# A change to a kernel

A Trainium2 kernel in raw Bass. Each change is traced through the code before it is run; then its result is given, and at the end why.

## The inputs

From the reference program:

~~~python
kernel_name = 'mk_seq_postln_d1_jaxref_r4_ed1e14'
~~~

The reference program's inputs, by name, type and shape:

~~~text
L0_attn_x: float32 [8, 512, 256]
L0_attn_Wqkv: float32 [256, 768]
L0_attn_Wout: float32 [256, 256]
L0_ffn_w1_w: float32 [1024, 256]
L0_ffn_w1_s: float32 [1024]
L0_ffn_w2_w: float32 [1024, 256]
L0_ffn_w2_s: float32 [1024]
L0_ffn_h1_w: float32 [1024, 1024]
L0_ffn_h1_s: float32 [1024]
L0_ffn_h2_w: float32 [1024, 1024]
L0_ffn_h2_s: float32 [1024]
L0_ffn_w3_w: float32 [256, 1024]
L0_ffn_w3_s: float32 [256]
~~~

## The kernel

This version passes the check below. Parts that the changes do not touch are left out, as marked.

~~~python
from contextlib import ExitStack
import numpy as np
import concourse.bass as bass
from concourse import mybir
ALU = mybir.AluOpType
ACT = mybir.ActivationFunctionType
AX = mybir.AxisListType
F32 = mybir.dt.float32
F32R = mybir.dt.float32r
U8 = mybir.dt.uint8
P = 128
NB = 8
TB = 512
NT = TB // P
D = 256
KD = D // P
H = 16
HD = D // H
HALF = HD // 2
HID = 1024
KH = HID // P
WINDOW = 128
EPS = 1e-5
MASKED = 3e38
GH = 4
NG = H // GH
STEPS = NG * NT
SLOT = 64
PARTS = 3 * HD
H8 = H // 2
NQK = 3
QK_A = (6 - 16, 12 - 16)
QK_B = (8 - 16, 14 - 16)
V_STEP = (3 - 16, 4 - 16)
HEAD_STEP = (7, 11, 15, 19)
PROJ_STEP = (21, 21)
TURN_STEP = (23, 23)
LOAD_X = 10
SPLIT_X = 17 - 32
LOAD_2, SPLIT_2 = 16, 17
QK_LOAD = (13 - 16, 13 - 16, 3, 4)
QK_STORES = 4 * 16
WHOLE = 2
MOVES = 8
WARM_FIRST, WARM_STEP, WARM_TIGHT = 14, 5, 3
TIGHT = (5, 7)
EARLY = (("P", 0), ("N", 0))
RAMP_LAST = (("V", 1), ("P", 0), ("P", 1), ("N", 0), ("N", 1))
def in_middle(use):
    return use[0] == "N" or use == ("P", NB - 1, 0)
LAG_NORM, LAG_TURN, LAG_WEIGH = 2, 3, 4
NPROB = 3
FFN_AT = 24
STEP_PIECES = 3
UNITS = 24
GLU_UNITS = 16
SILU_STEP = {0: (0, 1), 1: (2, 3), 3: (5,), 4: (6, 7)}
SILU_EARLY = {3: (4,)}
GATE_EARLY = {1: (0,), 4: (4, 5), 5: (6,)}
GATE_LATE = {1: (1,), 2: (2, 3), 5: (7,)}
HIGH_STEP = {1: (0,), 2: (1,), 3: (2, 3), 4: (4, 5), 5: (6,), 6: (7,)}
H1_STEP = (8, 8, 10, 11, 12, 14, 15, 16)
H_FIRST = ((0, 0), (0, 1), (0, 2), (1, 0), (1, 1), (1, 2), (0, 3), (1, 3))
SLOTS = 12
NRING = 3
SLOT_COLS = 4 * 2 * P
SLOT_STEP = (-2, -1, 0, 2, 3, 4, 6, 8, 8, 10, 11, 12)
RAW_STEP = (7, 12, 17) + tuple(FFN_AT + (4 * j - 6) // 3 for j in range(NRING, SLOTS))
STEP_END = FFN_AT + 16 * NB + 1
W3_STEP = 16 * NB + 6
W3_SPLIT = 16 * NB + 22
HALVES = (slice(0, TB // 2), slice(TB // 2, TB))
PAIRS = NB // 2
QK = KH // 2
PRODUCTS = 7
TILES = PRODUCTS * QK
OPENS = (0, 2, 3, 5)
ROWS = 16
NW = 10
NOP = 3
NH2 = 4
LAG_THIRD = 3
LEAD = 8
STEP_K0 = 16 * NB + 17
S_LOAD = 16 * (NB - 1) + 2
W_AHEAD = 9
HALVED = (TILES * PAIRS - QK - 1, TILES * PAIRS - 1)
WO_STEP = 6
def tile_of(u):
    return QK + u if u < QK else 12 + u
def raw_gelus(kappa):
    return [("B12", kappa), ("B21", kappa)] if kappa < 4 else [("B22", kappa - 4)] if kappa < 8 else (
        [("B11", kappa - 24)] if kappa >= 24 else [])
def raw_loads(kappa):
    return [("B22", kappa)] if kappa < 4 else (
        [("B11", kappa - 20), ("B21", kappa - 20)] if 20 <= kappa < 24 else [("B12", kappa - 24)] if kappa >= 24 else [])
def gelu_order():
    order = {}
    for K in range(-4, TILES * PAIRS):
        p, kappa = divmod(K, TILES)
        for name, kk in raw_gelus(kappa):
            pair = p + 1 if kappa >= 24 else p
            if pair < PAIRS:
                order[pair, name, kk] = len(order)
    return order
GELU_NO = gelu_order()
def att_block(T, step):
    b, r = divmod(T - step, STEPS)
    return b if r == 0 and 0 <= b < NB else None
def split_block(T):
    b = att_block(T, SPLIT_X)
    return 2 if T == SPLIT_2 else b if b is not None and b > 2 else None
def proj_block(T, step):
    if att_block(T + 1, step) == NB - 1:
        return NB - 1
    b = att_block(T, step)
    return b if b != NB - 1 else None
def ffn_block(T, step=0):
    return att_block(T, FFN_AT + step)
def misc_uses(T, early):
    uses = []
    for kind, steps in (("A", QK_A), ("B", QK_B), ("V", V_STEP), ("P", PROJ_STEP), ("N", TURN_STEP)):
        for n, step in enumerate(steps):
            b = (proj_block if kind == "P" else att_block)(T, step)
            if b is not None and (b > 0 or step >= 0) and ((kind, n) in EARLY and (kind, b) != ("P", NB - 1)) == early:
                uses.append((kind, b, n))
    return uses
def misc_order():
    order = []
    for T in range(FFN_AT + 16 * NB):
        order += misc_uses(T, True) + misc_uses(T, False)
    return order
MISC = misc_order()
MISC_NO = {use: n for n, use in enumerate(MISC)}
def glu_unit(m, up):
    return 4 * (m // 2) + 2 * up + m % 2
def unit_of(idx):
    if idx < GLU_UNITS:
        return ("U" if idx % 4 >= 2 else "G"), 2 * (idx // 4) + idx % 2
    return "H", idx - GLU_UNITS
def slot_units(j):
    return 4 * (j + 1) if j < 4 else GLU_UNITS + j - 3
def wait_count(eng, sem, count):
    if count > 0:
        eng.wait_ge(sem, count)
def build(nc, x, xT, wqkv, wout, wffn, wh2, w3, s1, s2, sh1, sh2, s3, cos, sin, lower, upper, bias, ident, out):
    x_v = x.rearrange("(b t p) d -> b p t d", b=NB, t=NT)
    out_v = out.rearrange("(b t p) d -> b p t d", b=NB, t=NT)
    with ExitStack() as ctx:
        def scratch(name, shape, dt=F32):
            return nc.dram_tensor(name, shape, dt, kind="Internal").ap()
        w_hi_d = scratch("w_hi_d", (SLOTS, P, SLOT_COLS))
        w_lo_d = scratch("w_lo_d", (SLOTS, P, SLOT_COLS))
        qk_d = scratch("qk_d", (2, 2 * H8, HALF, 3, 2, TB))
        x1_d = scratch("x1_d", (NB, P, NT, D))
        h1_d = scratch("h1_d", (NB, P, KH, TB))
        s_d = scratch("s_d", (2, QK, P, HID))
        wc_d = scratch("wc_d", (TILES, P, 2, TB))
        base = (nc.sbuf_base + 63) // 64 * 64
        cursor = [base]
        def sb(name, shape, dt=F32, at=None):
            size = int(np.prod(shape[1:])) * (1 if dt == U8 else 4)
            if at is None:
                at = cursor[0]
                cursor[0] += (size + 31) // 32 * 32
            return nc.alloc_sbuf_tensor_at(name, shape, dt, offset=at)
        def bank(name):
            return ctx.enter_context(nc.psum_tensor(name, [P, 512], F32))
        def sem(name):
            return ctx.enter_context(nc.semaphore(name))
        s1_s, s2_s, sh1_s, sh2_s = (sb(n, [P, KH]) for n in ("s1_s", "s2_s", "sh1_s", "sh2_s"))
        s3_s = sb("s3_s", [P, D])
        ident_s = sb("ident_s", [P, P])
        neg_half = sb("neg_half", [P, 4])
        s1_half, s12_half = sb("s1_half", [P, KH]), sb("s12_half", [P, KH])
        stats = sb("stats", [P, 4, 6])
        meanvar = sb("meanvar", [P, 4, 2])
        vareps, rstd0, rsq, rstd = (sb(n, [P, 4]) for n in ("vareps", "rstd0", "rsq", "rstd"))
        cstats = sb("cstats", [P, 4, 6])
        cmeanvar = sb("cmeanvar", [P, 4, 2])
        ring_at = cursor[0]
        ring_hi, ring_lo, ring_raw = [], [], []
        for i in range(NRING):
            ring_hi.append(sb(f"ring_hi{i}", [P, SLOT_COLS], F32R))
            ring_raw.append(sb(f"ring_raw{i}", [P, SLOT_COLS], at=cursor[0]))
            ring_lo.append(sb(f"ring_lo{i}", [P, SLOT_COLS], F32R))
        ring_end = cursor[0]
        bx_hi, bx_lo = sb("bx_hi", [P, KD, TB], F32R), sb("bx_lo", [P, KD, TB], F32R)
        zone_h0 = cursor[0]
        h0_hi, h0_lo = sb("h0_hi", [P, KH, TB], F32R), sb("h0_lo", [P, KH, TB], F32R)
        zone_h0_end = cursor[0]
        silu_s = [sb(f"silu_s{i}", [P, TB]) for i in range(2)]
        h0_s = [sb(f"h0_s{i}", [P, TB]) for i in range(2)]
        h1_s = h0_s
        zone_q = cursor[0]
        wq_hi, wq_lo = sb("wq_hi", [P, KD, 3 * D], F32R), sb("wq_lo", [P, KD, 3 * D], F32R)
        cos_s, sin_s = sb("cos_s", [P, TB]), sb("sin_s", [P, TB])
        xT_hi = sb("xT_hi", [P, KD, TB], F32R)
        xT_raw = sb("xT_raw", [P, KD, TB], at=cursor[0])
        xT_lo = sb("xT_lo", [P, KD, TB], F32R)
        rope_p, rope_q = sb("rope_p", [P, 2, TB]), sb("rope_q", [P, 2, TB])
        qk_hi, qk_lo = sb("qk_hi", [P, 2, TB], F32R), sb("qk_lo", [P, 2, TB], F32R)
        zone_slots = cursor[0]
        qk_s = [sb(f"qk_s{i}", [P, 2, 2, TB], F32R) for i in range(NQK)]
        v_s = [sb(f"v_s{i}", [P, NT, H, HD, 2]) for i in range(2)]
        merged_s = [sb(f"merged_s{i}", [P, GH, P]) for i in range(2)]
        prob = [sb(f"prob{i}", [P, GH, P]) for i in range(NPROB)]
        probT = [sb(f"probT{j}", [P, GH, 2 * P]) for j in range(NT)]
        low = [sb(f"low{i}", [P, GH]) for i in range(2)]
        total = [sb(f"total{i}", [P, GH]) for i in range(2)]
        inv = [sb(f"inv{i}", [P, GH]) for i in range(2)]
        head_hi = [sb(f"head_hi{i}", [P, TB], F32R) for i in range(2)]
        head_lo = [sb(f"head_lo{i}", [P, TB], F32R) for i in range(2)]
        attT_hi, attT_lo = sb("attT_hi", [P, KD, TB], F32R), sb("attT_lo", [P, KD, TB], F32R)
        wo_hi, wo_lo = sb("wo_hi", [P, KD, D], F32R), sb("wo_lo", [P, KD, D], F32R)
        x_s = sb("x_s", [P, NT, D])
        bias_s = sb("bias_s", [P, P])
        take_s, lower_s, upper_s = (sb(n, [P, P], U8) for n in ("take_s", "lower_s", "upper_s"))
        a_end = cursor[0]
        assert a_end <= nc.sbuf_usable_end, a_end
        cursor[0] = zone_h0
        wq_f = sb("wq_f", [P, KD, 3 * D])
        wo_f = sb("wo_f", [P, KD, D])
        lower_f, upper_f = sb("lower_f", [P, P]), sb("upper_f", [P, P])
        half1_hi, half1_lo = sb("half1_hi", [P, 2, TB], F32R), sb("half1_lo", [P, 2, TB], F32R)
        half0 = sb("half0", [P, 2, TB])
        assert cursor[0] <= zone_h0_end
        cursor[0] = zone_q
        wa, wb = ([sb(f"{n}{m}", [P, HID]) for m in range(QK)] for n in ("wa", "wb"))
        cursor[0] = zone_q
        op_hi, op_lo = [], []
        def operand_slot(i):
            op_hi.append(sb(f"op_hi{i}", [P, QK, TB], F32R))
            op_lo.append(sb(f"op_lo{i}", [P, QK, TB], F32R))
        for i in range(2):
            operand_slot(i)
        wc_hi_lo, wc_raw = [], []
        for i in range(NW):
            wc_raw.append(sb(f"wc_raw{i}", [P, TB], at=cursor[0] + 4 * TB))
            wc_hi_lo.append(sb(f"wc{i}", [P, 2, TB], F32R))
        w3_hi = sb("w3_hi", [P, KH, D], F32R)
        w3_raw = sb("w3_raw", [P, KH, D], at=cursor[0])
        w3_lo = sb("w3_lo", [P, KH, D], F32R)
        r0, r1, r2, r3, r4 = (sb(f"r{i}", [P, QK, TB]) for i in range(5))
        raw_of = {"B11": r0, "B21": r1, "B12": r2, "B22": r3}
        assert cursor[0] <= a_end, (cursor[0], a_end)
        cursor[0] = ring_at
        operand_slot(2)
        u2 = sb("u2", [P, QK, TB])
        u3 = sb("u3", [P, QK, TB])
        h2_s = [sb(f"h2_s{i}", [P, TB]) for i in range(NH2)]
        h2_hi = [sb(f"h2_hi{i}", [P, TB], F32R) for i in range(NH2)]
        h2_lo = [sb(f"h2_lo{i}", [P, TB], F32R) for i in range(NH2)]
        x1_s = sb("x1_s", [P, NT, D])
        y_s = sb("y_s", [P, NT, D])
        assert cursor[0] <= zone_h0_end, (cursor[0], zone_h0_end)
        source = (r0, r1, r0, r4, r1, r2, r3)
        banks = [bank(f"bank{i}") for i in range(8)]
        ps_ffn = banks[0:3]
        ps_score = banks[3:5]
        ps_probT, ps_head, ps_misc = banks[5], banks[6], banks[7]
        ps_first = {("A", 0): banks[0], ("B", 0): banks[1], ("A", 1): banks[2], ("B", 1): banks[6],
                    ("V", 0): banks[7], ("V", 1): banks[5]}
        ps_tile = (banks[7], banks[0], banks[1], banks[2])
        ps_y = (banks[3:5], banks[5:7])
        ps_half = (ps_tile[QK - 1], ps_y[0][0])
        N_CONST = 9
        const_in, const_set, zero_set = sem("const_in"), sem("const_set"), sem("zero_set")
        turns_in, x0_in, x0_hi, x0_split = sem("turns_in"), [sem("x00_in"), sem("x01_in")], sem("x0_hi"), sem("x0_split")
        wattn_in = [sem("wq0_in"), sem("wq1_in"), sem("wo_in")]
        wattn_hi, wattn_split = sem("wattn_hi"), sem("wattn_split")
        xT_in, xT_hi_ready, xT_ready = sem("xT_in"), sem("xT_hi_ready"), sem("xT_ready")
        x_in = sem("x_in")
        first_done, misc_done = sem("first_done"), sem("misc_done")
        rope_read, rope_sum, qk_high, qk_low = sem("rope_read"), sem("rope_sum"), sem("qk_high"), sem("qk_low")
        qk_out = sem("qk_out")
        qk_in = [sem(f"qk_in{i}") for i in range(NQK)]
        v_ready = sem("v_ready")
        score_done, copied, merged, low_ready = sem("score_done"), sem("copied"), sem("merged"), sem("low_ready")
        exp_done, probT_done, mask_done = sem("exp_done"), sem("probT_done"), sem("mask_done")
        head_done, head_read = sem("head_done"), sem("head_read")
        inv_ready, prob_ready = sem("inv_ready"), sem("prob_ready")
        head_hi_ready, att_in = sem("head_hi_ready"), [sem("att_in0"), sem("att_in1")]
        res_read = sem("res_read")
        stats_ready, mean_ready, rstd_step, rstd_ready = (
            sem("stats_ready"), sem("mean_ready"), sem("rstd_step"), sem("rstd_ready"))
        x1_ready, x1_out = sem("x1_ready"), sem("x1_out")
        bx_hi_ready, bx_ready = sem("bx_hi_ready"), sem("bx_ready")
        w_in = [sem(f"w_in{i}") for i in range(NRING)]
        w_hi_ready, w_split = sem("w_hi_ready"), sem("w_split")
        w_out = [sem(f"w_out{i}") for i in range(NRING)]
        ffn_done, tanh_ready, silu_ready, gate_ready = (
            sem("ffn_done"), sem("tanh_ready"), sem("silu_ready"), sem("gate_ready"))
        h0_hi_ready, h0_split, h1_ready = sem("h0_hi_ready"), sem("h0_split"), sem("h1_ready")
        h1_out = [sem("h1_out0"), sem("h1_out1")]
        wa_in, s_step, s_out = [sem(f"wa_in{m}") for m in range(QK)], sem("s_step"), sem("s_out")
        wc_in, wc_out = [sem(f"wc_in{i}") for i in range(NW)], [sem(f"wc_out{i}") for i in range(NW)]
        wc_hi, wc_split = sem("wc_hi"), sem("wc_split")
        w3_in, w3_scaled, w3_high, w3_split = sem("w3_in"), sem("w3_scaled"), sem("w3_high"), sem("w3_split")
        raw_in = {(n, kk): sem(f"raw_{n}_{kk}") for n in raw_of for kk in range(QK)}
        gelu_ready, t1_ready, t2_ready, t3_ready, n4_ready = (
            sem("gelu_ready"), sem("t1_ready"), sem("t2_ready"), sem("t3_ready"), sem("n4_ready"))
        op_high, op_split = sem("op_high"), sem("op_split")
        p1_ready, u2_ready, u3_ready, c_ready = sem("p1_ready"), sem("u2_ready"), sem("u3_ready"), sem("c_ready")
        h2_mm, h2_ready, h2_hi_ready, h2_split = sem("h2_mm"), sem("h2_ready"), sem("h2_hi_ready"), sem("h2_split")
        w3_done, y_done, y_sum = sem("w3_done"), sem("y_done"), sem("y_sum")
        cstats_ready, cmean_ready, crstd_step, crstd_ready = (
            sem("cstats_ready"), sem("cmean_ready"), sem("crstd_step"), sem("crstd_ready"))
        x1_in, y_ready, y_out = sem("x1_in"), sem("y_ready"), [sem("y_out0"), sem("y_out1")]
        def w_count(b, j):
            return 16 * (j // NRING + 1) if b == 0 else 16 * 4 + 32 * ((SLOTS * (b - 1) + j) // NRING + 1)
        def qk_count(g):
            return 64 * (g // NQK + 1) + (16 * MOVES - 64 if g % NQK < WHOLE else 0)
        def halves_made(b, hf):
            return 2 * b + hf
        def rotated(b, hf):
            return 2 * b + hf + 1
        def move_whole(eng, g, r):
            for j in range(2):
                at, lo = HALF * (GH * g + r + 2 * j), SLOT * r
                for qk in range(2):
                    eng.dma_start(qk_s[g][lo:lo + HD, qk, j].bitcast(F32),
                                  half0[64 * qk + at:64 * qk + at + HALF]).then_inc(qk_in[g], 16)
        def misc_bank(kind, b, n):
            if b == 0 and kind in "PN":
                return ps_ffn[(2, 0)[n] if kind == "P" else (2, 1)[n]]
            if b == NB - 1 and kind == "P" and n == 1:
                return ps_score[0]
            return ps_misc
        block = ctx.enter_context(nc.Block())
        @block.sync
        def _(sp):
            sp.dma_start(wq_f[:, 0], wqkv[:, 0]).then_inc(wattn_in[0], 16)
            for kc in range(KD):
                sp.dma_start(xT_raw[:, kc], xT[0][:, kc]).then_inc(x0_in[kc], 16)
            sp.dma_start(wq_f[:, 1], wqkv[:, 1]).then_inc(wattn_in[1], 16)
            for dst, src in ((cos_s, cos), (sin_s, sin)):
                sp.dma_start(dst[:], src).then_inc(turns_in, 16)
            for dst, src in ((bias_s, bias), (lower_f, lower), (upper_f, upper),
                             (ident_s, ident), (s1_s, s1), (s2_s, s2), (sh1_s, sh1), (sh2_s, sh2), (s3_s, s3.broadcast_to([P, D]))):
                sp.dma_start(dst[:], src).then_inc(const_in, 16)
            sp.dma_start(wo_f[:], wout).then_inc(wattn_in[2], 16)
            rows_d = [qk_d[hf].rearrange("h e s a t -> (h e) s a t") for hf in range(2)]
            def store_high(b, hf):
                sp.wait_ge(qk_high, halves_made(b, hf))
                src = half1_hi if b == 0 else qk_hi
                if b > 0:
                    for g in range(4 * (b - 1) + 2 * hf, 4 * (b - 1) + 2 * hf + 2):
                        sp.wait_ge(qk_in[g % NQK], qk_count(g))
                for rows, parts in ((slice(0, 64), slice(0, 2)), (slice(64, 128), slice(0, 3, 2))):
                    sp.dma_start(rows_d[hf][rows, parts],
                                 src[rows].bitcast(F32).unsqueeze(1).broadcast_to([64, 2, 2, TB])
                                 ).then_inc(qk_out, 16)
            def store_low(b, hf):
                sp.wait_ge(qk_low, halves_made(b, hf))
                src = half1_lo if b == 0 else qk_lo
                for rows, part in ((slice(0, 64), 2), (slice(64, 128), 1)):
                    sp.dma_start(rows_d[hf][rows, part], src[rows].bitcast(F32)).then_inc(qk_out, 16)
            def load_qk(b, hg):
                g, hf = 4 * b + hg, hg // 2
                sp.wait_ge(qk_out, QK_STORES * halves_made(b, hf))
                wait_count(sp, score_done, 8 * (g - 2))
                for qk in range(2):
                    for r in range(2):
                        h0 = qk * H8 + 4 * (hg % 2) + r
                        src = qk_d[hf, h0:h0 + 3:2].rearrange("j e s a t -> (e s a) j t")
                        sp.dma_start(qk_s[g % NQK][SLOT * r:SLOT * r + PARTS, qk].bitcast(F32),
                                     src).then_inc(qk_in[g % NQK], 16)
            def load_xT(b):
                sp.wait_ge(misc_done, MISC_NO["B", b - 1, 1] + 1)
                sp.dma_start(xT_raw[:], xT[b]).then_inc(xT_in, 16)
            def load_x(b):
                if b > 0:
                    sp.wait_ge(misc_done, MISC_NO["N", b - 1, 1] + 1)
                    sp.wait_ge(x1_out, 16 * b)
                sp.dma_start(x_s[:], x_v[b]).then_inc(x_in, 16)
            def store_x1(b):
                sp.wait_ge(x1_ready, 2 * b + 2)
                sp.dma_start(x1_d[b], x_s[:]).then_inc(x1_out, 16)
            def move_heads(b, hg):
                g = NG * b + hg
                sp.wait_ge(head_read, g + 1)
                if b > 0:
                    sp.wait_ge(misc_done, MISC_NO["P", b - 1, 1] + 1)
                rows = slice(64 * (hg % 2), 64 * (hg % 2) + 64)
                for dst, src in ((attT_hi, head_hi), (attT_lo, head_lo)):
                    sp.dma_start(dst[rows, hg // 2, :].bitcast(F32),
                                 src[g % 2][0:P:2, :].bitcast(F32)).then_inc(att_in[g % 2], 16)
            def load_weights(b, j):
                i = j % NRING
                wait_count(sp, ffn_done, UNITS * b + (slot_units(j - NRING) if j >= NRING else
                                                      slot_units(j + SLOTS - NRING) - UNITS))
                if b == 0:
                    wait_count(sp, w_out[i], 32 * (j // NRING))
                    sp.dma_start(ring_raw[i][:], wffn[j]).then_inc(w_in[i], 16)
                    return
                if b == 1:
                    sp.wait_ge(w_out[i], 32 * 4)
                sp.dma_start(ring_hi[i][:].bitcast(F32), w_hi_d[j]).then_inc(w_in[i], 16)
                sp.dma_start(ring_lo[i][:].bitcast(F32), w_lo_d[j]).then_inc(w_in[i], 16)
            def store_weights(j):
                i = j % NRING
                sp.wait_ge(w_split, j + 1)
                sp.dma_start(w_hi_d[j], ring_hi[i][:].bitcast(F32)).then_inc(w_out[i], 16)
                sp.dma_start(w_lo_d[j], ring_lo[i][:].bitcast(F32)).then_inc(w_out[i], 16)
            def store_h1(b, m):
                sp.wait_ge(h1_ready, KH * b + m + 1)
                sp.dma_start(h1_d[b, :, m, :], h1_s[m % 2][:]).then_inc(h1_out[m % 2], 16)
            def load_raw(pair, name, kk):
                if pair > 0:
                    after = {"B11": 8, "B21": 16, "B12": 20, "B22": 24}[name]
                    sp.wait_ge(op_split, TILES * (pair - 1) + after + kk + 1)
                    if name == "B11":
                        sp.wait_ge(n4_ready, QK * (pair - 1) + kk + 1)
                b, k = 2 * pair + (name[2] == "2"), kk + QK * (name[1] == "2")
                sp.dma_start(raw_of[name][:, kk, :], h1_d[b, :, k, :]).then_inc(raw_in[name, kk], 16)
            def load_raws(K):
                p, kappa = divmod(K, TILES)
                for name, kk in raw_loads(kappa):
                    pair = p + (kappa >= 20)
                    if pair < PAIRS:
                        load_raw(pair, name, kk)
            def load_w(c):
                p, t = divmod(c, TILES)
                o, m = divmod(t, QK)
                i = c % NW
                wait_count(sp, h2_mm, c - NW + 1)
                if p > 0:
                    if c - NW < TILES:
                        sp.wait_ge(wc_out[i], 16 * ((c - NW) // NW + 1))
                    sp.wait_ge(wc_out[t % NW], 16 * (t // NW + 1))
                    sp.dma_start(wc_hi_lo[i][:].bitcast(F32), wc_d[t]).then_inc(wc_in[i], 16)
                    return
                if c >= NW:
                    sp.wait_ge(wc_out[i], 16 * ((c - NW) // NW + 1))
                src = {0: wh2[m, :, 0:TB], 1: wh2[m, :, TB:2 * TB], 2: s_d[0, m, :, 0:TB], 3: s_d[1, m, :, 0:TB],
                       4: wh2[QK + m, :, TB:2 * TB], 5: s_d[1, m, :, TB:2 * TB], 6: s_d[0, m, :, TB:2 * TB]}[o]
                sp.dma_start(wc_raw[i][:], src).then_inc(wc_in[i], 16)
            def store_w(c):
                sp.wait_ge(wc_split, c + 1)
                sp.dma_start(wc_d[c], wc_hi_lo[c % NW][:].bitcast(F32)).then_inc(wc_out[c % NW], 16)
            def load_s(m):
                if m == 0:
                    sp.wait_ge(misc_done, MISC_NO["B", NB - 1, 1] + 1)
                    sp.wait_ge(rope_read, 4 * NB)
                    sp.wait_ge(qk_low, halves_made(NB - 1, 1))
                sp.dma_start(wa[m][:], wh2[m]).then_inc(wa_in[m], 16)
                sp.dma_start(wb[m][:], wh2[QK + m]).then_inc(wa_in[m], 16)
            def store_s(m):
                sp.wait_ge(s_step, 4 * m + 4)
                sp.dma_start(s_d[0, m], wa[m][:]).then_inc(s_out, 16)
                sp.dma_start(s_d[1, m], wb[m][:]).then_inc(s_out, 16)
            sp.wait_ge(rope_sum, rotated(0, 0))
            move_whole(sp, 0, 0)
            sp.wait_ge(first_done, 6)
            sp.dma_start(xT_raw[:], xT[1]).then_inc(xT_in, 16)
            for r in range(2):
                move_whole(sp, 1, r)
            store_high(0, 1)
            store_low(0, 1)
            for j in range(NRING):
                load_weights(0, j)
            for T in range(STEP_END):
                for hf in range(2):
                    b = att_block(T, QK_B[hf] + 3)
                    if b is not None and b > 0:
                        store_high(b, hf)
                        store_low(b, hf)
                for j in range(SLOTS):
                    b = ffn_block(T, SLOT_STEP[j])
                    if b is not None and b > 0:
                        load_weights(b, j)
                    if j >= NRING and T == RAW_STEP[j]:
                        load_weights(0, j)
                    if T == RAW_STEP[j] + 2:
                        store_weights(j)
                for hg in range(NG):
                    b = att_block(T, HEAD_STEP[hg])
                    if b is not None:
                        move_heads(b, hg)
                if T == 2:
                    load_qk(0, 2)
                for hg in range(NG):
                    b = att_block(T, QK_LOAD[hg])
                    if b is not None and (b > 0 or hg == 3):
                        load_qk(b, hg)
                b = att_block(T, SPLIT_X - 2)
                if b is not None and b > 2:
                    load_xT(b)
                b = att_block(T, TURN_STEP[1])
                if b is not None:
                    store_x1(b)
                b = att_block(T, LOAD_X)
                if b is not None:
                    load_x(b)
                for m in range(KH):
                    b = ffn_block(T, H1_STEP[m])
                    if b is not None:
                        store_h1(b, m)
                for m in range(QK):
                    if T == S_LOAD + 3 * m:
                        load_s(m)
                    if T == S_LOAD + 3 * m + 4:
                        store_s(m)
                if T == W3_STEP:
                    sp.wait_ge(head_done, STEPS * NB)
                    sp.dma_start(w3_raw[:], w3).then_inc(w3_in, 16)
                if T >= STEP_K0 - LEAD:
                    if T == STEP_K0 - LEAD:
                        sp.wait_ge(bx_ready, KD * NB)
                        sp.wait_ge(x1_out, 16 * NB)
                        for i in range(2):
                            sp.wait_ge(h1_out[i], 16 * KH)
                    load_raws(T - STEP_K0)
                    if T >= STEP_END - W_AHEAD:
                        if T == STEP_END - W_AHEAD:
                            sp.wait_ge(s_out, 16 * 2 * QK)
                        load_w(T - STEP_END + W_AHEAD)
                    if T - STEP_END + 3 >= 0:
                        store_w(T - STEP_END + 3)
            def results(b):
                for pair in range(2):
                    t = slice(2 * pair, 2 * pair + 2)
                    sp.wait_ge(y_ready, 2 * b + pair + 1)
                    sp.dma_start(out_v[b][:, t], y_s[:, t]).then_inc(y_out[pair], 16)
            def load_x1(b):
                wait_count(sp, y_sum, 2 * b)
                sp.dma_start(x1_s[:], x1_d[b]).then_inc(x1_in, 16)
            for i in range(2):
                sp.wait_ge(h1_out[i], 16 * NB * KH // 2)
            sp.wait_ge(ffn_done, UNITS * NB)
            for G in range(TILES * PAIRS):
                p, t = divmod(G, TILES)
                if G + W_AHEAD < TILES * PAIRS:
                    load_w(G + W_AHEAD)
                if G + 3 < TILES:
                    store_w(G + 3)
                load_raws(G + LEAD)
                if t == 14:
                    load_x1(2 * p)
                if t == 27:
                    results(2 * p)
                    load_x1(2 * p + 1)
                if t == 7 and p > 0:
                    results(2 * p - 1)
            results(NB - 1)
            for pair in range(2):
                sp.wait_ge(y_out[pair], 16 * NB)
        @block.tensor
        def _(pe):
            def passes(w_h, w_l, a_h, a_l):
                return (w_h, a_h), (w_h, a_l), (w_l, a_h)
            def project_qk(acc, hf, second, kc):
                at = 2 * P * hf + P * second
                for n, (w, a) in enumerate(passes(wq_hi[:, kc, at:at + P], wq_lo[:, kc, at:at + P],
                                                  xT_hi[:, kc, :], xT_lo[:, kc, :])):
                    mm = pe.matmul(acc[:, :], w, a, start=(kc == 0 and n == 0), stop=(kc == KD - 1 and n == 2))
                return mm
            def project_v(acc, pair, kc):
                for u in range(2):
                    t = slice((2 * pair + u) * P, (2 * pair + u + 1) * P)
                    for n, (w, a) in enumerate(passes(wq_hi[:, kc, 2 * D:3 * D], wq_lo[:, kc, 2 * D:3 * D],
                                                      xT_hi[:, kc, t], xT_lo[:, kc, t])):
                        mm = pe.matmul(acc[:, u * D:(u + 1) * D], a, w, start=(kc == 0 and u == 0 and n == 0),
                                       stop=(kc == KD - 1 and n == 2), skip_group_check=True)
                return mm
            def project_out(acc, pair):
                for u in range(2):
                    t = slice((2 * pair + u) * P, (2 * pair + u + 1) * P)
                    for kc in range(KD):
                        for n, (w, a) in enumerate(passes(wo_hi[:, kc, :], wo_lo[:, kc, :],
                                                          attT_hi[:, kc, t], attT_lo[:, kc, t])):
                            mm = pe.matmul(acc[:, u * D:(u + 1) * D], a, w,
                                           start=(u == 0 and kc == 0 and n == 0),
                                           stop=(kc == KD - 1 and n == 2), skip_group_check=True)
                return mm
            def misc_free(no):
                if no == 0:
                    pe.wait_ge(v_ready, 2)
                    return
                kind, b, n = [use for use in MISC[:no] if misc_bank(*use) is ps_misc][-1]
                if kind in "AB":
                    pe.wait_ge(rope_read, 4 * b + 2 * n + (2 if kind == "B" else 1))
                elif kind == "V":
                    pe.wait_ge(v_ready, 2 * b + n + 1)
                elif kind == "P":
                    pe.wait_ge(res_read, 2 * b + n + 1)
                else:
                    pe.wait_ge(bx_ready, KD * b + n + 1)
            def misc(kind, b, n):
                no = MISC_NO[kind, b, n]
                acc = misc_bank(kind, b, n)
                if acc is ps_misc:
                    misc_free(no)
                if kind in "AB":
                    pe.wait_ge(xT_ready, b)
                    for kc in range(KD):
                        mm = project_qk(ps_misc, n, kind == "B", kc)
                elif kind == "V":
                    pe.wait_ge(xT_ready, b)
                    for kc in range(KD):
                        mm = project_v(ps_misc, n, kc)
                elif kind == "P":
                    for i in range(2):
                        pe.wait_ge(att_in[i], 32 * KD * (b + 1))
                    if acc is ps_score[0]:
                        pe.wait_ge(merged, 2 * STEPS * NB)
# ... lines 608 to 632 left out
            def prob_transpose(T):
                pe.wait_ge(prob_ready, T + 1)
                if T == 0:
                    pe.wait_ge(v_ready, 2)
                else:
                    pe.wait_ge(mask_done, T)
                for c in range(GH):
                    mm = pe.transpose(ps_probT[:, c * P:(c + 1) * P], prob[T % NPROB][:, c, :], ident_s[:, :])
                mm.then_inc(probT_done, 1)
# ... lines 642 to 676 left out
            def ring_ready(b, j):
                if b == 0:
                    pe.wait_ge(w_split, j + 1)
                else:
                    pe.wait_ge(w_in[j % NRING], w_count(b, j))
            def piece(b, q):
                if q < GLU_UNITS:
# ... lines 684 to 691 left out
                if part == 0:
                    bank_free(b, idx)
                acc, hi, lo = ps_ffn[idx % 3], ring_hi[j % NRING], ring_lo[j % NRING]
                for u in range(2):
                    if q < GLU_UNITS:
                        at = (2 * (q % 4) + u) * P
                        a_h, a_l = bx_hi[:, u, :], bx_lo[:, u, :]
                        first, last = u == 0, u == 1
                    else:
                        k = 2 * part + u
                        at = k * P
                        if idx == GLU_UNITS:
                            pe.wait_ge(h0_split, KH * b + k + 1)
                        a_h, a_l = h0_hi[:, k, :], h0_lo[:, k, :]
                        first, last = k == 0, k == KH - 1
                    for n, (w, a) in enumerate(passes(hi[:, at:at + P], lo[:, at:at + P], a_h, a_l)):
                        mm = pe.matmul(acc[:, :], w, a, start=(first and n == 0), stop=(last and n == 2))
                if q < GLU_UNITS or part == 3:
                    mm.then_inc(ffn_done, 1)
            def warm(acc, a, w, count):
                for _ in range(count):
                    pe.matmul(acc[:, :], a, w, start=True, stop=True)
# ... lines 714 to 810 left out
            def halved_tile(G):
# ... lines 812 to 818 left out
                for half in range(2):
                    tok = HALVES[half]
                    for kk in range(QK):
                        at = slice(kk * P, (kk + 1) * P)
                        for n, (wt, a) in enumerate(passes(w[:, 0, at], w[:, 1, at],
                                                           op_hi[(PRODUCTS * p + o) % NOP][:, kk, tok],
                                                           op_lo[(PRODUCTS * p + o) % NOP][:, kk, tok])):
# ... lines 826 to 832 left out
            def tile(G):
                p, t = divmod(G, TILES)
                o, m = divmod(t, QK)
                O = PRODUCTS * p + o
# ... lines 837 to 842 left out
                for kk in range(QK):
                    if m == 0:
                        pe.wait_ge(op_split, QK * O + kk + 1)
                    at = slice(kk * P, (kk + 1) * P)
                    for n, (wt, a) in enumerate(passes(w[:, 0, at], w[:, 1, at],
                                                       op_hi[O % NOP][:, kk, :], op_lo[O % NOP][:, kk, :])):
                        mm = pe.matmul(ps_tile[m][:, :], wt, a, start=(o in OPENS and kk == 0 and n == 0),
# ... lines 850 to 867 left out
        def _(act):
            def stage_v(b, pair, src):
                wait_count(act, head_done, STEPS * (b - 1))
                dst = v_s[b % 2][:, 2 * pair:2 * pair + 2].rearrange("p t h d x -> p (t h d) x")
                act.activation(dst[:, :, 0], src[:, :], ACT.Copy).then_inc(v_ready, 1)
            def qk_top(b, hf):
                act.wait_ge(rope_sum, rotated(b, hf))
                wait_count(act, qk_out, QK_STORES * (halves_made(b, hf) - 1))
                dst = half1_hi if b == 0 else qk_hi
                act.activation(dst[:], rope_p[:], ACT.Copy).then_inc(qk_high, 1)
            def copy_scores(T):
                for r in range(2):
                    act.wait_ge(score_done, 2 * T + r + 1)
                    wait_count(act, exp_done, T - 1)
                    act.activation(merged_s[T % 2][:, r::2, :],
                                   ps_score[r][:, :].rearrange("p (h n) -> p h n", h=2)[:, :, P:2 * P],
                                   ACT.Copy).then_inc(copied, 1)
            def exponentials(T):
                act.wait_ge(low_ready, T + 1)
                wait_count(act, probT_done, T - NPROB + 1)
                wait_count(act, inv_ready, T - 1)
                for c in range(GH):
                    a = act.activation(prob[T % NPROB][:, c, :], merged_s[T % 2][:, c, :], ACT.Exp,
                                       bias=low[T % 2][:, c:c + 1], scale=-1.0,
                                       accum_out=total[T % 2][:, c:c + 1])
                a.then_inc(exp_done, 1)
            def head_top(b, hg):
                g = NG * b + hg
                act.wait_ge(head_done, NT * (g + 1))
                wait_count(act, att_in[g % 2], 32 * (g // 2))
                act.activation(head_hi[g % 2][:, :], ps_head[:, :], ACT.Copy).then_inc(head_hi_ready, 1)
            def bx_top(b, kc):
                act.wait_ge(misc_done, MISC_NO["N", b, kc] + 1)
                wait_count(act, ffn_done, UNITS * (b - 1) + GLU_UNITS)
                act.activation(bx_hi[:, kc, :], misc_bank("N", b, kc)[:, :], ACT.Copy).then_inc(bx_hi_ready, 1)
            def gate_tanh(b, m):
                act.wait_ge(ffn_done, UNITS * b + glu_unit(m, 0) + 1)
                wait_count(act, gate_ready, KH * b + m - 1)
                act.activation(silu_s[m % 2][:], ps_ffn[glu_unit(m, 0) % 3][:, :], ACT.Tanh,
                               scale=s1_half[:, m:m + 1]).then_inc(tanh_ready, 1)
            def h0_top(b, m):
                act.wait_ge(gate_ready, KH * b + m + 1)
                if b == 0:
                    act.wait_ge(qk_out, QK_STORES)
                    for g in range(WHOLE):
                        act.wait_ge(qk_in[g], qk_count(g))
                wait_count(act, ffn_done, UNITS * b)
                act.activation(h0_hi[:, m, :], h0_s[m % 2][:], ACT.Copy).then_inc(h0_hi_ready, 1)
            def h1_copy(b, m):
                idx = GLU_UNITS + m
                act.wait_ge(ffn_done, UNITS * b + idx + 1)
                if m < 2:
                    act.wait_ge(h0_split, KH * (b + 1))
                else:
                    act.wait_ge(h1_out[m % 2], 16 * (KH // 2 * b + m // 2))
                act.activation(h1_s[m % 2][:], ps_ffn[idx % 3][:, :], ACT.Copy).then_inc(h1_ready, 1)
            def weight_top(j):
                act.wait_ge(w_in[j % NRING], w_count(0, j))
                act.activation(ring_hi[j % NRING][:], ring_raw[j % NRING][:], ACT.Copy).then_inc(w_hi_ready, 1)
            def raw_gelu(pair, name, kk):
                raw = raw_of[name][:, kk, :]
                act.wait_ge(raw_in[name, kk], 16 * (pair + 1))
                act.activation(raw, raw, ACT.Gelu,
                               scale=sh1_s[:, kk + QK * (name[1] == "2"):kk + QK * (name[1] == "2") + 1]
                               ).then_inc(gelu_ready, 1)
            def raw_gelus_of(K):
                p, kappa = divmod(K, TILES)
                for name, kk in raw_gelus(kappa):
                    pair = p + (kappa >= 24)
                    if pair < PAIRS:
                        raw_gelu(pair, name, kk)
            def operand_top(K):
                p, kappa = divmod(K, TILES)
                o, kk = divmod(kappa, QK)
                O = PRODUCTS * p + o
# ... lines 943 to 953 left out
            def w_top(c):
                act.wait_ge(wc_in[c % NW], 16 * (c // NW + 1))
                act.activation(wc_hi_lo[c % NW][:, 0, :], wc_raw[c % NW][:], ACT.Copy).then_inc(wc_hi, 1)
            def tile_read(G):
# ... lines 958 to 962 left out
                else:
                    U = ROWS * p + m
# ... lines 965 to 968 left out
            def h2_top(U):
                act.wait_ge(h2_ready, U + 1)
                wait_count(act, w3_done, U - NH2 + 1)
                act.activation(h2_hi[U % NH2][:], h2_s[U % NH2][:], ACT.Copy).then_inc(h2_hi_ready, 1)
# ... lines 973 to 1004 left out
            for T in range(STEP_END):
# ... lines 1006 to 1041 left out
                for hf in range(2):
                    a = att_block(T, QK_B[hf] + 2)
                    if a is not None and a > 0:
                        qk_top(a, hf)
                for j in range(SLOTS):
                    if T == RAW_STEP[j] + 1:
                        weight_top(j)
# ... lines 1049 to 1075 left out
        def _(dve):
            def rope_first(b, hf, src):
                dve.wait_ge(qk_low, halves_made(b, hf) - 1)
                dve.tensor_tensor(rope_p[:, 0, :], src[:, :], cos_s[:], ALU.mult)
                dve.tensor_tensor(rope_q[:, 1, :], src[:, :], sin_s[:], ALU.mult).then_inc(rope_read, 1)
            def rope_second(src):
                dve.tensor_tensor(rope_q[:, 0, :], src[:, :], sin_s[:], ALU.mult)
                dve.tensor_tensor(rope_p[:, 1, :], src[:, :], cos_s[:], ALU.mult).then_inc(rope_read, 1)
# ... lines 1084 to 1122 left out
            def inverse(T):
                dve.wait_ge(exp_done, T + 1)
                wait_count(dve, prob_ready, T - 1)
                dve.reciprocal(inv[T % 2][:], total[T % 2][:]).then_inc(inv_ready, 1)
            def head_low(b, hg):
                g = NG * b + hg
                dve.wait_ge(head_hi_ready, g + 1)
                dve.tensor_tensor(head_lo[g % 2][:, :], ps_head[:, :], head_hi[g % 2][:, :].bitcast(F32),
                                  ALU.subtract).then_inc(head_read, 1)
            def residual(b, pair):
                dve.wait_ge(misc_done, MISC_NO["P", b, pair] + 1)
                if pair == 0:
                    dve.wait_ge(x_in, 16 * (b + 1))
                r = x_s[:, 2 * pair:2 * pair + 2, :]
                dve.tensor_tensor(r, misc_bank("P", b, pair)[:, :].rearrange("p (t d) -> p t d", t=2), r,
                                  ALU.add).then_inc(res_read, 1)
                dve.wait_ge(res_read, 2 * b + pair + 1)
                statistics(x_s, stats, meanvar, pair, b, stats_ready, mean_ready)
            def statistics(src, raw, mv, pair, b, stats_sem, mean_sem):
                for u in range(2):
                    dve.bn_stats(raw[:, 2 * pair + u, :], src[:, 2 * pair + u, :]).then_inc(stats_sem, 1)
                dve.wait_ge(stats_sem, 2 * (2 * b + pair) + 2)
                dve.nop(nofuse=True)
                for u in range(2):
                    dve.bn_aggr(mv[:, 2 * pair + u, :], raw[:, 2 * pair + u, :]).then_inc(mean_sem, 1)
            def normed(src, mv, pair, b, rstd_sem, ready):
                dve.wait_ge(rstd_sem, 2 * b + pair + 1)
                for u in range(2):
                    t = 2 * pair + u
                    op = dve.tensor_scalar(src[:, t, :], src[:, t, :], mv[:, t, 0:1], rstd[:, t:t + 1],
                                           ALU.subtract, ALU.mult)
                op.then_inc(ready, 1)
            def bx_low(b, kc):
                dve.wait_ge(bx_hi_ready, KD * b + kc + 1)
                dve.tensor_tensor(bx_lo[:, kc, :], misc_bank("N", b, kc)[:, :], bx_hi[:, kc, :].bitcast(F32),
                                  ALU.subtract).then_inc(bx_ready, 1)
            def swish(b, m):
                dve.wait_ge(tanh_ready, KH * b + m + 1)
                dve.scalar_tensor_tensor(silu_s[m % 2][:], silu_s[m % 2][:], 1.0,
                                         ps_ffn[glu_unit(m, 0) % 3][:, :], ALU.add, ALU.mult).then_inc(silu_ready, 1)
            def gating(b, m):
                dve.wait_ge(ffn_done, UNITS * b + glu_unit(m, 1) + 1)
                dve.wait_ge(silu_ready, KH * b + m + 1)
                if m < 2:
                    wait_count(dve, h1_out[m], 16 * KH // 2 * b)
                else:
                    dve.wait_ge(h0_split, KH * b + m - 1)
                dve.scalar_tensor_tensor(h0_s[m % 2][:], ps_ffn[glu_unit(m, 1) % 3][:, :], s12_half[:, m:m + 1],
                                         silu_s[m % 2][:], ALU.mult, ALU.mult).then_inc(gate_ready, 1)
            def x_top(b):
                dve.wait_ge(xT_in, 16 * b)
                dve.tensor_copy(xT_hi[:], xT_raw[:]).then_inc(xT_hi_ready, 1)
            def weight_bottom(j):
                dve.wait_ge(w_hi_ready, j + 1)
                dve.tensor_tensor(ring_lo[j % NRING][:], ring_raw[j % NRING][:], ring_hi[j % NRING][:].bitcast(F32),
                                  ALU.subtract).then_inc(w_split, 1)
            def operand_bottom(K):
                p, kappa = divmod(K, TILES)
                o, kk = divmod(kappa, QK)
                O = PRODUCTS * p + o
                dve.wait_ge(op_high, K + 1)
                dve.tensor_tensor(op_lo[O % NOP][:, kk, :], source[o][:, kk, :], op_hi[O % NOP][:, kk, :].bitcast(F32),
                                  ALU.subtract).then_inc(op_split, 1)
            def sum_t1(K):
                p, kappa = divmod(K, TILES)
                kk = kappa - 4
                dve.wait_ge(t3_ready, QK * p + kk + 1)
                dve.wait_ge(gelu_ready, GELU_NO[p, "B11", kk] + 1)
                dve.tensor_tensor(r2[:, kk, :], r2[:, kk, :], r0[:, kk, :], ALU.subtract).then_inc(t1_ready, 1)
# ... lines 1192 to 1227 left out
            for T in range(STEP_END):
# ... lines 1229 to 1277 left out
                if T == 1:
                    dve.wait_ge(first_done, 6)
                    x_top(1)
                for j in range(NRING, SLOTS):
                    if T == RAW_STEP[j] + 1:
                        weight_bottom(j)
# ... lines 1284 to 1305 left out
            def tile_sum(G):
# ... lines 1307 to 1310 left out
                if G in HALVED:
                    U = ROWS * p + t - 12
# ... lines 1313 to 1334 left out
                else:
                    U = ROWS * p + t - 12
# ... lines 1337 to 1340 left out
            def last_bottom(half):
                U, tok = ROWS * PAIRS - 1, HALVES[half]
                dve.wait_ge(h2_hi_ready, U + 1 + half)
                dve.wait_ge(w3_done, U - NH2 + 1)
                dve.tensor_tensor(h2_lo[U % NH2][:, tok], h2_s[U % NH2][:, tok], h2_hi[U % NH2][:, tok].bitcast(F32),
                                  ALU.subtract).then_inc(h2_split, 1)
            def h2_bottom(U):
                dve.wait_ge(h2_hi_ready, U + 1)
                wait_count(dve, w3_done, U - NH2 + 1)
                dve.tensor_tensor(h2_lo[U % NH2][:], h2_s[U % NH2][:], h2_hi[U % NH2][:].bitcast(F32),
                                  ALU.subtract).then_inc(h2_split, 1)
            units = {TILES * p + tile_of(u): ROWS * p + u for p in range(PAIRS) for u in range(ROWS)}
            for G in range(TILES * PAIRS + 2):
# ... lines 1354 to 1358 left out
                K = G + LEAD
# ... lines 1360 to 1376 left out
        def _(pool):
            def rotate(b, hf):
                n = 2 * b + hf
                pool.wait_ge(rope_read, 2 * n + 2)
                pool.tensor_tensor(rope_p[:, 0, :], rope_p[:, 0, :], rope_q[:, 0, :], ALU.subtract)
                pool.tensor_tensor(rope_p[:, 1, :], rope_p[:, 1, :], rope_q[:, 1, :], ALU.add).then_inc(rope_sum, 1)
            def qk_bottom(b, hf):
                pool.wait_ge(qk_high, halves_made(b, hf))
                pool.wait_ge(rope_sum, rotated(b, hf))
                wait_count(pool, qk_out, QK_STORES * (halves_made(b, hf) - 1))
                hi, lo = (half1_hi, half1_lo) if b == 0 else (qk_hi, qk_lo)
                pool.tensor_tensor(lo[:], rope_p[:], hi[:].bitcast(F32), ALU.subtract).then_inc(qk_low, 1)
            def x_bottom(b):
                pool.wait_ge(xT_hi_ready, b)
                pool.tensor_tensor(xT_lo[:], xT_raw[:], xT_hi[:].bitcast(F32), ALU.subtract).then_inc(xT_ready, 1)
            def h0_bottom(b, m):
                pool.wait_ge(h0_hi_ready, KH * b + m + 1)
                pool.tensor_tensor(h0_lo[:, m, :], h0_s[m % 2][:], h0_hi[:, m, :].bitcast(F32),
                                   ALU.subtract).then_inc(h0_split, 1)
            def weight_bottom(j):
                pool.wait_ge(w_hi_ready, j + 1)
                pool.tensor_tensor(ring_lo[j % NRING][:], ring_raw[j % NRING][:], ring_hi[j % NRING][:].bitcast(F32),
                                   ALU.subtract).then_inc(w_split, 1)
            def inverse_deviation(b, pair, mv, mean_sem, step, ready):
# ... lines 1401 to 1417 left out
            def normalise(T):
                pool.wait_ge(inv_ready, T + 1)
                p = prob[T % NPROB]
                pool.tensor_tensor(p[:], p[:], inv[T % 2][:].unsqueeze(2).broadcast_to([P, GH, P]),
                                   ALU.mult).then_inc(prob_ready, 1)
            def scale_w3():
                pool.wait_ge(w3_in, 16)
                pool.tensor_tensor(w3_raw[:], w3_raw[:], s3_s[:].unsqueeze(1).broadcast_to([P, KH, D]),
                                   ALU.mult).then_inc(w3_scaled, 1)
# ... lines 1427 to 1455 left out
            def w_bottom(c):
                pool.wait_ge(wc_hi, c + 1)
                pool.tensor_tensor(wc_hi_lo[c % NW][:, 1, :], wc_raw[c % NW][:],
                                   wc_hi_lo[c % NW][:, 0, :].bitcast(F32), ALU.subtract).then_inc(wc_split, 1)
# ... lines 1460 to 1464 left out
            for T in range(STEP_END):
# ... lines 1466 to 1482 left out
                for hf in range(2):
                    a = att_block(T, QK_B[hf] + 2)
                    if a is not None and a > 0:
                        qk_bottom(a, hf)
                for j in range(NRING):
                    if T == RAW_STEP[j] + 1:
                        weight_bottom(j)
# ... lines 1490 to 1530 left out
def kernel(**inputs):
# ... lines 1532 to 1535 left out
    def chunks(w, k):
        return w.reshape(-1, P, k, P).transpose(0, 3, 2, 1)
    def pairs(w):
        return chunks(w, KD).reshape(KH // 2, 2, P, KD, P).transpose(0, 2, 1, 3, 4)
    glu = np.stack([pairs(a["ffn_w1_w"]), pairs(a["ffn_w2_w"])], axis=2).reshape(KH // 2, P, SLOT_COLS)
    ffn = np.concatenate([glu, chunks(a["ffn_h1_w"], KH).reshape(KH, P, HID)], axis=0)
    wqk = a["attn_Wqkv"][:, :2 * D].reshape(D, 2, 2, H8, 2, HALF).transpose(0, 2, 4, 1, 3, 5).reshape(D, 2 * D)
# ... lines 1543 to 1557 left out
    for name, array in arrays.items():
        array = np.ascontiguousarray(array)
        feed[f"in_{name}"] = array
        args[name] = nc.dram_tensor(f"in_{name}", array.shape, mybir.dt.from_np(array.dtype), kind="ExternalInput").ap()
    out = nc.dram_tensor("out_0", (NB * TB, D), F32, kind="ExternalOutput").ap()
# ... lines 1563 to 1566 left out
~~~

## The check

Each version is built for the chip and then run in the instruction-level simulator with its race detector on. The run must end, and the outputs must be finite and agree with the reference within bounds. A version can fail by a data race, a semaphore race, a deadlock, NaN or inf, wrong values, a read of memory that it has not written, or a refusal by the build. The simulator fills memory that was never written with NaN and refuses most reads of bytes that still belong to an earlier tile.

## Change 1, to the kernel above

~~~diff
--- before.py
+++ after.py
@@ -149,8 +149,7 @@
     with ExitStack() as ctx:
         def scratch(name, shape, dt=F32):
             return nc.dram_tensor(name, shape, dt, kind="Internal").ap()
-        w_hi_d = scratch("w_hi_d", (SLOTS, P, SLOT_COLS))
-        w_lo_d = scratch("w_lo_d", (SLOTS, P, SLOT_COLS))
+        w_d = scratch("w_d", (SLOTS, P, 2, SLOT_COLS))
         qk_d = scratch("qk_d", (2, 2 * H8, HALF, 3, 2, TB))
         x1_d = scratch("x1_d", (NB, P, NT, D))
         h1_d = scratch("h1_d", (NB, P, KH, TB))
@@ -179,11 +178,12 @@
         cstats = sb("cstats", [P, 4, 6])
         cmeanvar = sb("cmeanvar", [P, 4, 2])
         ring_at = cursor[0]
-        ring_hi, ring_lo, ring_raw = [], [], []
+        ring_hi, ring_lo, ring_raw, ring_both = [], [], [], []
         for i in range(NRING):
-            ring_hi.append(sb(f"ring_hi{i}", [P, SLOT_COLS], F32R))
-            ring_raw.append(sb(f"ring_raw{i}", [P, SLOT_COLS], at=cursor[0]))
-            ring_lo.append(sb(f"ring_lo{i}", [P, SLOT_COLS], F32R))
+            ring_raw.append(sb(f"ring_raw{i}", [P, SLOT_COLS], at=cursor[0] + 4 * SLOT_COLS))
+            ring_both.append(sb(f"ring_both{i}", [P, 2, SLOT_COLS], F32R))
+            ring_hi.append(ring_both[i][:, 0])
+            ring_lo.append(ring_both[i][:, 1])
         ring_end = cursor[0]
         bx_hi, bx_lo = sb("bx_hi", [P, KD, TB], F32R), sb("bx_lo", [P, KD, TB], F32R)
         zone_h0 = cursor[0]
@@ -308,7 +308,7 @@
             sem("cstats_ready"), sem("cmean_ready"), sem("crstd_step"), sem("crstd_ready"))
         x1_in, y_ready, y_out = sem("x1_in"), sem("y_ready"), [sem("y_out0"), sem("y_out1")]
         def w_count(b, j):
-            return 16 * (j // NRING + 1) if b == 0 else 16 * 4 + 32 * ((SLOTS * (b - 1) + j) // NRING + 1)
+            return 16 * (j // NRING + 1) if b == 0 else 16 * 4 + 16 * ((SLOTS * (b - 1) + j) // NRING + 1)
         def qk_count(g):
             return 64 * (g // NQK + 1) + (16 * MOVES - 64 if g % NQK < WHOLE else 0)
         def halves_made(b, hf):
@@ -391,18 +391,16 @@
                 wait_count(sp, ffn_done, UNITS * b + (slot_units(j - NRING) if j >= NRING else
                                                       slot_units(j + SLOTS - NRING) - UNITS))
                 if b == 0:
-                    wait_count(sp, w_out[i], 32 * (j // NRING))
+                    wait_count(sp, w_out[i], 16 * (j // NRING))
                     sp.dma_start(ring_raw[i][:], wffn[j]).then_inc(w_in[i], 16)
                     return
                 if b == 1:
-                    sp.wait_ge(w_out[i], 32 * 4)
-                sp.dma_start(ring_hi[i][:].bitcast(F32), w_hi_d[j]).then_inc(w_in[i], 16)
-                sp.dma_start(ring_lo[i][:].bitcast(F32), w_lo_d[j]).then_inc(w_in[i], 16)
+                    sp.wait_ge(w_out[i], 16 * 4)
+                sp.dma_start(ring_both[i][:].bitcast(F32), w_d[j]).then_inc(w_in[i], 16)
             def store_weights(j):
                 i = j % NRING
                 sp.wait_ge(w_split, j + 1)
-                sp.dma_start(w_hi_d[j], ring_hi[i][:].bitcast(F32)).then_inc(w_out[i], 16)
-                sp.dma_start(w_lo_d[j], ring_lo[i][:].bitcast(F32)).then_inc(w_out[i], 16)
+                sp.dma_start(w_d[j], ring_both[i][:].bitcast(F32)).then_inc(w_out[i], 16)
             def store_h1(b, m):
                 sp.wait_ge(h1_ready, KH * b + m + 1)
                 sp.dma_start(h1_d[b, :, m, :], h1_s[m % 2][:]).then_inc(h1_out[m % 2], 16)
~~~

### Trace

1. The hunks in order.
 - DRAM scratch: `w_hi_d` and `w_lo_d` become one `w_d` of shape (12, 128, 2, 1024).
 - SBUF ring: `ring_raw{i}` is placed at `cursor[0] + 4 * SLOT_COLS`, a new `ring_both{i}` [128, 2, 1024] F32R is allocated, and `ring_hi`, `ring_lo` become access patterns on its halves.
 - `w_count`: the increment per load for b > 0 goes from 32 to 16.
 - `load_weights`: the waits on `w_out[i]` go to `16 * (j // NRING)` and `16 * 4`; two loads become one.
 - `store_weights`: two stores become one, with one increment of 16 on `w_out[i]`.

2. Addresses. SLOT_COLS = 4 * 2 * 128 = 1024, so a half is 4096 bytes. Let c be the cursor at the start of trip i. Before: `ring_hi` at c, `ring_raw` and `ring_lo` both at c + 4096, cursor ends at c + 8192. After: `ring_raw` at c + 4096 with `at` given, so the cursor does not move; `ring_both` at c, size 2 * 1024 * 4 = 8192, cursor ends at c + 8192. Trips i = 0, 1, 2 start at ring_at, +8192, +16384, and `ring_end` is ring_at + 24576 in both versions. Every later tensor keeps its address, and the assertions about space see the same numbers.

3. Which half is which? `ring_both[i][:, 0]` covers c to c + 4095, the old high part. `ring_both[i][:, 1]` covers c + 4096 to c + 8191, the old low part and exactly the bytes of `ring_raw`. The raw data therefore still lies under the low part and not under the high part. Closed by the 4 * SLOT_COLS offset.

4. Can the consumers index an access pattern as they indexed a tensor? `weight_top` writes `ring_hi[j % NRING][:]`, a [128, 1024] F32R pattern from a [128, 1024] raw tensor. `weight_bottom` on Pool (j < 3) and on DVE (j >= 3) writes `ring_lo[...][:]` and reads `ring_hi[...][:].bitcast(F32)`. The PE reads `hi[:, at:at + P]`, with `at` at most 7 * 128 = 896, ending at 1024. Chained slicing of a pattern is already used by `out_v[b][:, t]` and `xT[0][:, kc]`, and `bitcast` is applied to sliced patterns such as `bx_hi[:, kc, :]`. Dim 0 steps one row of the tensor, now 2048 elements, and dim 1 steps one element. That meets the rule in the Trainium skill's "SBUF — State Buffer" that partitions come from dim 0 stepping exactly one row.

5. Does the subtraction in place remain sound? Output and first input are the same 4096 bytes with the same element order, so each element is read at the position where it is written; the second input is the disjoint high half. The three ranges are byte for byte those of before, so no partial overlap arises.

6. DMA shapes. `w_d[j]` is [128, 2, 1024], contiguous, 8192 bytes for each partition. `ring_both[i][:]` is [128, 2, 1024], contiguous inside a partition. Order of the halves: the store writes half 0 from the high part and half 1 from the low part, and the load returns them to the same places. No later dimension steps a partition. Both sides are bitcast to F32 or are F32, so no cast is asked of the sync queue. Even one descriptor per 4 KiB run gives few descriptors, far below 65,535.

7. `w_out` by hand. Slot 0 is stored for j = 0, 3, 6, 9: values 16, 32, 48, 64. Load j = 3 of b = 0 waits 16 * 1, the store of j = 0. Load j = 6 waits 32, the store of j = 3. Load j = 9 waits 48. Load j = 11 on slot 2 waits 16 * 3 = 48, after stores of 2, 5, 8. For j < 3 the count is 0 and `wait_count` skips. For b = 1 the wait is 64, all four stores. Could one store's partial increments stand in for another's? Store j is issued after `w_split >= j + 1`, which needs the load of j, itself issued after the earlier store's full count. At most one store per slot semaphore is in flight, so each threshold has one meaning.

8. `w_in` by hand. Block 0 gives four loads per slot: 64. `w_count(0, 0)` = 16, `w_count(0, 11)` = 16 * 4 = 64. `w_count(1, 0)` = 64 + 16 * 1 = 80, the fifth load. `w_count(1, 11)` = 64 + 16 * (11 // 3 + 1) = 128, the eighth. `w_count(2, 0)` = 64 + 16 * (12 // 3 + 1) = 144, the ninth. Last, `w_count(7, 11)` = 64 + 16 * ((72 + 11) // 3 + 1) = 64 + 16 * 28 = 512, and the slot has received 4 + 7 * 4 = 32 loads, 512. Every threshold is reachable and exact.

9. Can the load overwrite a slot in use? Load (1, 0) waits `ffn_done >= 24 + slot_units(9) - 24` = 22, after the last unit of slot j = 9 in block 0. Load (1, 3) waits 24 + slot_units(0) = 28, after the first four units of block 1. One DMA now covers both halves, and those waits precede it as they preceded both before. The PE finishes a unit only after the load's `w_in` threshold, so successive loads on one slot semaphore are also separated. "DMA: Bandwidth & Descriptors" warns that two DMAs sharing one semaphore can fill each other's counts; here only one is in flight per slot.

10. Does the high part of block 0 stay ordered against the store? Load j = 3 only writes raw bytes, while ACT writes the high part after `w_in` of that load. The load itself followed `w_out[0] >= 16`, whose single store read both halves. So the store of j = 0 has ended before either half changes. For DRAM, the load of `w_d[0]` at b = 1 follows `w_out[0] >= 64`, which includes its store; `w_d[9]` is stored on the same slot and is covered too. Who writes the low half read by the store? `weight_bottom`, closed by `w_split >= j + 1`.

11. Deadlock and late reuse. The sync queue keeps its positions for stores and loads: `store_weights(j)` at RAW_STEP[j] + 2, for example j = 0 at T = 9, and load j = 3 at RAW_STEP[3] = 24 + (12 - 6) // 3 = 26. The required store is issued earlier on the queue. The last stores: j = 11 at 24 + 38 // 3 + 2 = 38, before load (1, 2) at T = 24 + 16 + 0 = 40. Ring reuse by `op_hi2`, `op_lo2` and `u2` is at unchanged addresses. The body of `operand_top` is left out; the change neither moves its buffers nor adds a longer access to the ring, since the final load is consumed by the time `ffn_done` reaches its last value.

12. Old names: every printed use of `w_hi_d` and `w_lo_d` is replaced; the sync program, where all of their transfers stand, is printed in full. `piece` reads through the same `ring_hi` and `ring_lo` lists.

13. Weighing. No fault was met. The riskiest new access is the merged load of `w_d[j]` into both halves at b = 1, closed by `sp.wait_ge(w_out[i], 16 * 4)` and the `ffn_done` wait, with `w_count` giving 80 to the reader. The forecast is a pass.

Verdict before the run: it passes the check (chance of passing: 95 in 100).

### Result

The version passed the check. It also gave the right result on a Trainium2 chip.

## Why change 1 passed

A near version read memory that it had not written, or went out of bounds:

~~~text
RuntimeError: Attempt to read data for sbuf tensor ring_both0_66 (id: 23) accessed memory that's potentially conflicting with
  - ring_hi0_67 (line 165, 
~~~

From that version to this one:

~~~diff
--- before.py
+++ after.py
@@ -181,8 +181,8 @@
         ring_hi, ring_lo, ring_raw, ring_both = [], [], [], []
         for i in range(NRING):
-            ring_both.append(sb(f"ring_both{i}", [P, 2, SLOT_COLS], at=cursor[0]))
-            ring_hi.append(sb(f"ring_hi{i}", [P, SLOT_COLS], F32R))
-            ring_raw.append(sb(f"ring_raw{i}", [P, SLOT_COLS], at=cursor[0]))
-            ring_lo.append(sb(f"ring_lo{i}", [P, SLOT_COLS], F32R))
+            ring_raw.append(sb(f"ring_raw{i}", [P, SLOT_COLS], at=cursor[0] + 4 * SLOT_COLS))
+            ring_both.append(sb(f"ring_both{i}", [P, 2, SLOT_COLS], F32R))
+            ring_hi.append(ring_both[i][:, 0])
+            ring_lo.append(ring_both[i][:, 1])
         ring_end = cursor[0]
         bx_hi, bx_lo = sb("bx_hi", [P, KD, TB], F32R), sb("bx_lo", [P, KD, TB], F32R)
@@ -397,9 +397,9 @@
                 if b == 1:
                     sp.wait_ge(w_out[i], 16 * 4)
-                sp.dma_start(ring_both[i][:], w_d[j]).then_inc(w_in[i], 16)
+                sp.dma_start(ring_both[i][:].bitcast(F32), w_d[j]).then_inc(w_in[i], 16)
             def store_weights(j):
                 i = j % NRING
                 sp.wait_ge(w_split, j + 1)
-                sp.dma_start(w_d[j], ring_both[i][:]).then_inc(w_out[i], 16)
+                sp.dma_start(w_d[j], ring_both[i][:].bitcast(F32)).then_inc(w_out[i], 16)
             def store_h1(b, m):
                 sp.wait_ge(h1_ready, KH * b + m + 1)
~~~

The easiest place to break was the first read of the joined buffer, `sp.dma_start(w_d[j], ring_both[i][:].bitcast(F32))` in `store_weights(0)`. Its bytes are written by `weight_top` and `weight_bottom` through `ring_hi` and `ring_lo`. The lines that keep this right are `ring_hi.append(ring_both[i][:, 0])` and `ring_lo.append(ring_both[i][:, 1])`: both halves are views of one tensor, so producer and store use the same name.

The near version laid out the same bytes, but as separate tensors `ring_both0`, `ring_hi0`, `ring_raw0` and `ring_lo0`. The message reports a read of `ring_both0` whose bytes conflict with `ring_hi0`. The rule comes from the message and the stated check: for most reads in the simulator, bytes must be read under the tensor that holds them. The reading instruction is not named; the store for j = 0 is likely.

`ring_raw` still overlaps the low half. It is filled and read under its own name, then `weight_bottom` writes every low byte through `ring_both` before the store. `sp.wait_ge(w_split, j + 1)` orders the store behind that.

The halved counts also fit: four stores give 64 on `w_out[i]`, and `w_count(7, 11)` is 64 + 16 * 28 = 512 for 4 + 28 = 32 loads.

The trace in hindsight. Steps 3, 7 and 8 carried the forecast: raw bytes under the low half, and counts matching one transfer for each slot. Recounted, 16, 32, 48, 64 and 80, 128, 144, 512 all hold, as do the offsets and the steps 9, 26, 38 and 40. 

The gap is ownership by tensor name. Step 10 asks who writes the low half and closes it by `w_split`, but never tests under which name; steps 3 and 4 only establish bytes and legal indexing. The near version failed at exactly that point.

Step 11 rests on the left-out body of `operand_top`. The pass settles that chained slicing with `bitcast` builds and that the merged DMA keeps the halves in place.

To carry over. When two tensors are joined so that one DMA moves both, check that every producer writes through views of the tensor the DMA reads, as the simulator refuses most reads through one tensor of bytes last written through another tensor at the same address; then recount each semaphore threshold for one transfer instead of two.
